# A change to a kernel

A Trainium2 kernel in Tile for eight cores. Each change is traced through the code before it is run; then its result is given, and at the end why.

## The inputs

From the reference program:

~~~python
kernel_name = 'mk_adj_resnorm_d4_adj_512_b93380'
~~~

The reference program's inputs, by name, type and shape, before any split over the cores:

~~~text
x: bfloat16 [2708, 512]
adj: bfloat16 [2708, 2708]
L0_gnn_W: bfloat16 [512, 512]
L0_gnn_b: bfloat16 [512]
L1_gnn_W_Q: bfloat16 [512, 512]
L1_gnn_W_K: bfloat16 [512, 512]
L1_gnn_W_V: bfloat16 [512, 512]
L2_gnn_Wq: bfloat16 [512, 512]
L2_gnn_bq: bfloat16 [512]
L2_gnn_Wk: bfloat16 [512, 512]
L2_gnn_bk: bfloat16 [512]
L2_gnn_Wv: bfloat16 [512, 512]
L2_gnn_bv: bfloat16 [512]
L3_gnn_W: bfloat16 [512, 512]
L3_gnn_b: bfloat16 [512]
~~~

## The kernel

This version passes the check below. Lines that stand in the diff are not repeated here, as marked.

~~~python
import math
from concourse import mybir
import concourse.bass as bass
from concourse.masks import make_identity
F32 = mybir.dt.float32
BF = mybir.dt.bfloat16
HF = mybir.dt.float16
ALU = mybir.AluOpType
ACTF = mybir.ActivationFunctionType
AX = mybir.AxisListType
N = 2708
D = 512
R = 8
L = 339
W = (128, 128, 83)
O = (0, 128, 256)
T = 3
W2 = W[2]
W2L = N - (R - 1) * L - O[2]
REM = N - 2 * R * 128
KU = (R, R, -(-REM // 128))
KT = sum(KU)
KBASE = (0, R, 2 * R)
KL = REM - (KU[2] - 1) * 128
CB = (0, R * 128, 2 * R * 128)
CW = (R * 128, R * 128, REM)
SL = D // R
ISQ = 1.0 / math.sqrt(D)
GROUPS = [list(range(8))]
MESH = ("core_a", "core_b", "hbm")
def input_shard_spec():
    return {
        "L0_gnn_W": (MESH, None),
        "L1_gnn_W_K": (MESH, None),
        "L2_gnn_Wk": (None, MESH),
        "L2_gnn_Wv": (MESH, None),
    }
def rows(k):
    return KL if k == KT - 1 else 128
def kernel(tc, ins, outs):
    nc = tc.nc
    adj, x, out = ins["adj"], ins["x"], outs[0]
    pid = nc.sync.partition_id()
    with (
        tc.sbuf_pool(name="cst", bufs=1) as cst,
        tc.sbuf_pool(name="big", bufs=1) as big,
        tc.sbuf_pool(name="wk", bufs=3) as wk,
        tc.tile_pool(name="dram", bufs=1, space=bass.MemoryType.DRAM) as dram,
        tc.psum_pool(name="tp", bufs=2) as tpp,
        tc.psum_pool(name="acc", bufs=2) as accp,
        tc.psum_pool(name="sps", bufs=4) as sp,
        tc.manual_schedule(),
    ):
        nc.scalar.preload_act_table_set("natural_log_exp_and_others")
        def load_w(key, name, tag):
            pool, bufs = (big, 3) if tag == "PT" else (cst, 1)
# ... lines 57 to 66 stand in the diff
            nc.sync.dma_start(out=A[:, t, :], in_=adj[bass.ds(row0 + O[t], 128), :])
        nc.sync.dma_start(out=A[0:W2L, 2, :], in_=adj[bass.ds(row0 + O[2], W2L), :])
        row4 = nc.s_assert_within(row0 + (O[2] + W2L) - 4 * (pid // 7), 0, N - (W2 - W2L),
# ... lines 70 to 77 stand in the diff
            r0, r1 = (0, 4) if h == 0 else (4, 7)
            nc.sync.dma_start(out=X[u][:, r0:r1, :], in_=xr[O[u]:O[u] + 128, r0:r1, :])
            if h == 1:
# ... lines 81 to 99 stand in the diff
            for i, key in enumerate(("L0_gnn_b", "L2_gnn_bv", "L3_gnn_b")):
                nc.sync.dma_start(out=bb[:, i, :], in_=ins[key].rearrange("(o d) -> o d", o=1).to_broadcast([128, D]))
        idb = cst.tile([128, 128], BF, name="idb")
        make_identity(nc, idb[:])
        idh = cst.tile([128, 128], HF, name="idh")
        nc.gpsimd.tensor_copy(idh[:], idb[:])
        idf = cst.tile([128, 128], F32, name="idf")
        nc.gpsimd.tensor_copy(idf[:], idb[:])
        ones = cst.tile([1, 128], BF, name="ones")
        nc.vector.memset(ones[:], 1.0)
        onesf = cst.tile([1, 128], F32, name="onesf")
        nc.vector.memset(onesf[:], 1.0)
# ... lines 112 to 118 stand in the diff
        nc.vector.memset(dg[:], 1.0)
        def spread(dst, src, pattern):
            with tc.collective(replica_groups=GROUPS, shared_outs=[dst], sems=1) as cc:
                inc = cc.remote_dma_broadcast_einops(dst, src, remote_sem=cc.sems[0], repeat=pattern)
                cc.wait_inc(cc.sems[0], inc, acquire=[dst])
# ... lines 124 to 130 stand in the diff
            n = SPLIT if t == 2 else N
            nc.vector.tensor_scalar(out=junk[0:w, 0:n], in0=A[0:w, t, 0:n], scalar1=1.0, scalar2=0.0, op0=ALU.mult,
                                    op1=ALU.add, accum_out=dg[0:w, t, 0:1])
            if n < N:
                nc.scalar.activation(junk[0:w, n:N], A[0:w, t, n:N], ACTF.Copy, accum_out=dg[0:w, t, 1:2])
                nc.vector.tensor_tensor(out=dg[0:w, t, 0:1], in0=dg[0:w, t, 0:1], in1=dg[0:w, t, 1:2], op=ALU.add)
        def pack_rest(t):
            w = W[t]
            nc.gpsimd.tensor_copy(Ar[0:w, t, 0:7 * W2].rearrange("p (r f) -> p r f", r=7),
                                  A[0:w, t, 0:7 * L].rearrange("p (r l) -> p r l", r=7)[:, :, O[2]:L])
            nc.gpsimd.tensor_copy(Ar[0:w, t, 7 * W2:REM], A[0:w, t, 7 * L + O[2]:N])
        def transpose_a(t, u, cp):
            w = W[t]
            ps = tpp.tile([128, R, 128], BF, name="tpA", tag="tp")
            for j in range(KU[u]):
                k = KBASE[u] + j
                m = rows(k)
                src = A[0:w, t, j * L + O[u]:j * L + O[u] + m] if u < 2 else Ar[0:w, t, j * 128:j * 128 + m]
                nc.tensor.transpose(ps[0:m, j, 0:w], src, idb[0:w, 0:w])
            full = KU[u] - (u == 2)
# ... lines 151 to 181 stand in the diff
        nc.sync.dma_start(out=disr[0:KL, KU[2] - 1:KU[2]],
# ... lines 183 to 197 stand in the diff
        for c in range(4):
            ps = accp.tile([128, D], BF, name="tpW", tag="acc")
# ... lines 200 to 217 stand in the diff
            for c in range(4):
                nc.vector.tensor_scalar(out=qb[:, c, :], in0=idb[:], scalar1=0.0, scalar2=qs[:, c:c + 1],
                                        op0=ALU.mult, op1=ALU.add)
        def g1_product():
            g["p"] = accp.tile([128, 4, SL], F32, name="gps", tag="acc")
            for m in range(4):
                for c in range(4):
                    nc.tensor.matmul(g["p"][:, m, :], lhsT=wqt[:, c, m * 128:(m + 1) * 128], rhs=wkt[:, c, :],
                                     start=(c == 0), stop=False)
                for c in range(4):
                    nc.tensor.matmul(g["p"][:, m, :], lhsT=qb[:, c, :], rhs=wkt[:, c, :], start=False, stop=(c == 3))
            nc.vector.tensor_reduce(out=gm[:, 0:1], in_=g["p"][:], op=ALU.max, axis=AX.XY, apply_absolute_value=True)
        def g1_max():
            g["m"] = accp.tile([128, 128], F32, name="mps", tag="acc")
            nc.tensor.matmul(g["m"][0:1, :], lhsT=gm[:, 0:1], rhs=idf[:], start=True, stop=True)
            nc.vector.tensor_reduce(out=gx[:], in_=g["m"][0:1, :], op=ALU.max, axis=AX.X)
            nc.vector.tensor_scalar(out=gx[:], in0=gx[:], scalar1=1e-30, scalar2=None, op0=ALU.max)
        def g1_scale():
# ... lines 236 to 243 stand in the diff
        def scale_x(k0, k1):
            for k in range(k0, k1):
                u = 0 if k < R else 1 if k < 2 * R else 2
                j, m = k - KBASE[u], rows(k)
                s = disg[0:m, j, u:u + 1] if u < 2 else disr[0:m, j:j + 1]
                nc.vector.tensor_scalar(out=X[u][0:m, j, :], in0=X[u][0:m, j, :], scalar1=s, scalar2=None,
                                        op0=ALU.mult)
        def xk(k, c):
            u = 0 if k < R else 1 if k < 2 * R else 2
            return X[u][0:rows(k), k - KBASE[u], c * 128:(c + 1) * 128]
        hps = [sp.tile([128, 256], F32, name="hps", tag="s") for c in range(4)]
        def hidden(k0, k1):
            for k in range(k0, k1):
                for c in range(4):
                    nc.tensor.matmul(hps[c][:], lhsT=xk(k, c), rhs=AT[0:rows(k), k, 0:256],
                                     start=(k == 0), stop=(k == KT - 1))
        scale_x(0, 4)
        hidden(0, 4)
        g1_mean()
        scale_x(4, 8)
        g1_product()
        scale_x(8, 10)
        hidden(4, 7)
        g1_max()
        scale_x(10, 12)
        hidden(7, 10)
        g1_scale()
        scale_x(12, KT)
        hidden(10, KT)
        res = []
        for t in range(T):
            r = wk.tile([128, D], F32, name="res")
            nc.vector.tensor_tensor(out=r[0:W[t], :], in0=xl[0:W[t], t, :], in1=bb[0:W[t], 0, :], op=ALU.add)
            res.append(r)
# ... lines 278 to 296 stand in the diff
            w = W[t]
            wp = w + w % 2
            ps = tpp.tile([128, 4, wp], HF, name="tpX", tag="tp")
            for c in range(4):
                nc.tensor.transpose(ps[:, c, 0:w], xs[layer][t][0:w, c * 128:(c + 1) * 128], idh[0:w, 0:w])
            ht = wk.tile([128, 4, w], HF, name="ht", tag=f"ht{t}", bufs=2)
            nc.scalar.copy(ht[:], ps[:, :, 0:w])
            hts[layer][t] = ht
        def project(ht, t, w):
            ps = accp.tile([128, D], F32, name="pj", tag="acc")
            for c in range(4):
                nc.tensor.matmul(ps[0:W[t], :], lhsT=ht[:, c, :], rhs=w(c), start=(c == 0), stop=(c == 3))
            return ps
        Hs, Vs, tts, vls = {}, {}, {}, {}
        def send_h(layer, u):
            H = big.tile([128, R, 4, W[u]], HF, name=f"H{layer}{u}", tag=f"H{u}")
            Hs[layer, u] = H
            spread(H[:], hts[layer][u][:], "R p c f -> S p R c f")
        def send_v(layer, u):
            if layer not in Vs:
                Vs[layer] = [big.tile([128, KU[i], D], BF, name=f"V{layer}{i}", tag=f"{'H' if layer == 3 else 'V'}{i}")
                             for i in range(T)]
            V, vl = Vs[layer], vls[layer, u]
            if u < 2:
                spread(V[u][:], vl[:], "R p f -> S p R f")
                return
            vd = dram.tile([R * W2, D], BF, name="vd")
            spread(vd[:], vl[0:W2, :], "R p f -> S (R p) f")
            n = (KU[2] - 1) * 128
            nc.sync.dma_start(out=V[2][:, 0:KU[2] - 1, :], in_=vd[0:n, :].rearrange("(k p) d -> p k d", p=128))
            nc.sync.dma_start(out=V[2][0:KL, KU[2] - 1, :], in_=vd[n:REM, :])
        G1 = cst.tile([128, 4, R, SL], HF, name="G1")
        G2 = cst.tile([128, 4, R, SL], BF, name="G2")
        crow = cst.tile([1, R, SL], BF, name="crow")
        packg = cst.tile([128, R, 9, SL], BF, name="packg")
        def left(layer, t):
            w, ht = W[t], hts[layer][t]
            ps = accp.tile([128, 4, w], F32, name="tt", tag="acc")
            for c in range(4):
                for k in range(4):
                    gk = (G1 if layer == 1 else G2)[:, k, 2 * c:2 * c + 2, :]
                    nc.tensor.matmul(ps[:, c, :], lhsT=gk, rhs=ht[:, k, :], start=(k == 0),
                                     stop=(k == 3 and layer == 1))
                if layer == 2:
                    nc.tensor.matmul(ps[:, c, :], lhsT=crow[:, 2 * c:2 * c + 2, :], rhs=ones[:, 0:w],
                                     start=False, stop=True)
            tt = wk.tile([128, 4, w], HF if layer == 1 else BF, name="tt", tag=f"tt{t}", bufs=1)
            nc.vector.tensor_scalar(out=tt[:], in0=ps[:], scalar1=1.0 if layer == 1 else ISQ / 2, scalar2=None,
                                    op0=ALU.mult)
            tts[layer, t] = tt
        def values(layer, t):
            w = W[t]
            ps = project(hts[layer][t], t, (lambda c: wv[:, c, :]) if layer == 1 else (lambda c: packg[:, :, c, :]))
            vl = wk.tile([128, D], BF, name="vl")
            if layer == 1:
                nc.scalar.copy(vl[0:w, :], ps[0:w, :])
            else:
                nc.vector.tensor_tensor(out=vl[0:w, :], in0=ps[0:w, :], in1=bb[0:w, 1, :], op=ALU.add)
            vls[layer, t] = vl
        def end0(t):
# ... lines 357 to 396 stand in the diff
            for c in range(4):
# ... lines 398 to 421 stand in the diff
                self.Pt = [wk.tile([128, N], BF, name="Pt") for t in range(T)]
                self.mx = [wk.tile([128, 6], F32, name="mx") for t in range(T)]
                self.nm = [wk.tile([128, T], F32, name="nm") for t in range(T)]
                self.sm = [wk.tile([128, T], F32, name="sm") for t in range(T)]
                self.fs = [wk.tile([128, T], F32, name="f") for t in range(T)]
                self.rss = [wk.tile([128, 5], F32, name="ss") for t in range(T)]
                self.PT = {}
            def scores(self, u, t):
                layer, w = self.layer, W[t]
                H, Pt, mx, nm, sm, fs = Hs[layer, u], self.Pt[t], self.mx[t], self.nm[t], self.sm[t], self.fs[t]
                S = big.tile([128, R * 128], F32, name="S", bufs=3)
                for g in range(2):
                    ps = sp.tile([128, 4, W[u]], F32, name="sps", tag="s")
                    for c in range(4):
                        nc.tensor.matmul(ps[0:w, :, :], lhsT=tts[layer, t][:, c, :], rhs=H[:, 4 * g:4 * g + 4, c, :],
                                         start=(c == 0), stop=(c == 3))
                    if u < 2:
                        src = ps[0:w, :, :]
                        if g == 0:
                            av = A[0:w, t, 0:4 * L].rearrange("p (r l) -> p r l", r=4)[:, :, O[u]:O[u] + 128]
                        else:
                            av = A[0:w, t, O[u] + 4 * L - 211:O[u] + 4 * L - 211 + 4 * L].rearrange(
                                "p (r l) -> p r l", r=4)[:, :, 211:L]
                        sv = S[0:w, g * 512:g * 512 + 512].rearrange("p (r f) -> p r f", r=4)
                    else:
                        c0 = g * 4 * W2
                        c1 = min(c0 + 4 * W2, REM)
                        src = ps[0:w, :, :].rearrange("p r f -> p (r f)")[:, 0:c1 - c0]
                        av = Ar[0:w, t, c0:c1]
                        sv = S[0:w, c0:c1]
                    nc.vector.tensor_tensor_reduce(
                        out=sv, in0=src, in1=av, scale=1.0 if layer == 1 else 2.0, scalar=-3.0e38,
# ... lines 454 to 462 stand in the diff
                                     scale=sc1[0:w, :] if layer == 1 else 1.0, accum_out=sm[0:w, u:u + 1])
            def rescale(self, t):
                w = W[t]
                for v in range(T - 1):
                    p = self.Pt[t][0:w, CB[v]:CB[v] + CW[v]]
                    nc.vector.tensor_scalar(out=p, in0=p, scalar1=self.fs[t][0:w, v:v + 1], scalar2=None, op0=ALU.mult)
            def total(self, t):
                w, ss = W[t], self.rss[t]
                nc.vector.tensor_tensor_reduce(out=ss[0:w, 0:T], in0=self.sm[t][0:w, :], in1=self.fs[t][0:w, :],
                                               scale=1.0, scalar=0.0, op0=ALU.mult, op1=ALU.add,
                                               accum_out=ss[0:w, 3:4])
                nc.vector.reciprocal(ss[0:w, 4:5], ss[0:w, 3:4])
            def transpose_p(self, t, u):
                w = W[t]
                if u == 0:
                    self.PT[t] = big.tile([128, KT, w], BF, name="PT", bufs=3)
                PT = self.PT[t]
                ps = tpp.tile([128, R, w + w % 2], BF, name="tpP", tag="tp")
                for j in range(KU[u]):
                    k = KBASE[u] + j
                    m = rows(k)
                    nc.tensor.transpose(ps[0:m, j, 0:w], self.Pt[t][0:w, k * 128:k * 128 + m], idb[0:w, 0:w])
                full = KU[u] - (u == 2)
                cp = act if u == 1 else dve
                cp(PT[:, KBASE[u]:KBASE[u] + full, :], ps[:, 0:full, 0:w])
                if u == 2:
                    act(PT[0:KL, KT - 1, :], ps[0:KL, full, 0:w])
            def apply(self, t, hooks):
                layer, w, V = self.layer, W[t], Vs[self.layer]
                pv = accp.tile([128, D], F32, name="pv", tag="acc")
                for k in range(KT):
                    u = 0 if k < R else 1 if k < 2 * R else 2
                    nc.tensor.matmul(pv[0:w, :], lhsT=self.PT[t][0:rows(k), k, :],
# ... lines 496 to 517 stand in the diff
                self.apply(1, {3: [lambda: tp(2, 1)], 7: [lambda: tp(2, 2), lambda: self.total(2)],
                               14: [lambda: transpose_x(nl, 0)], 17: [lambda: after(0)]})
                self.apply(2, {13: [lambda: transpose_x(nl, 1)], 16: [lambda: after(1)]})
        left(1, 0)
        values(1, 0)
        left(1, 1)
        values(1, 1)
        transpose_x(1, 2)
        send_h(1, 2)
        crp = accp.tile([128, SL], F32, name="crp", tag="acc")
        for c in range(4):
            nc.tensor.matmul(crp[0:1, :], lhsT=bqt[:, c:c + 1], rhs=wk2s[:, c, :], start=(c == 0), stop=(c == 3))
        act(pack[0:1, 8, :], crp[0:1, :])
        at = Attention(1)
        at.scores(0, 0)
        left(1, 2)
        values(1, 2)
        for u in range(T):
            send_v(1, u)
# ... lines 537 to 551 stand in the diff
        values(2, 0)
        left(2, 1)
        transpose_x(2, 2)
        send_h(2, 2)
        values(2, 1)
        at = Attention(2)
        at.scores(0, 0)
        at.scores(0, 1)
        left(2, 2)
        values(2, 2)
        for u in range(T):
            send_v(2, u)
        at.scores(1, 0)
        at.scores(1, 1)
        at.scores(0, 2)
        at.scores(2, 0)
# ... lines 568 to 591 stand in the diff
                                 rhs=V[u][0:rows(k), j, :], start=(k == 0), stop=(k == KT - 1))
        pool3(0, 0)
        transpose_x(3, 2)
# ... lines 595 to 615 stand in the diff
            base = (R - 1) * L + O[t]
            nc.sync.dma_start(out=out[base:base + w, :], in_=Og[t][0:w, R - 1, :])
~~~

## The check

Each version is built for the chip and then run in the instruction-level simulator with its race detector on. The run must end, and the outputs must be finite and agree with the reference within bounds. A version can fail by a data race, a semaphore race, a deadlock, NaN or inf, wrong values, a read of memory that it has not written, or a refusal by the build. The simulator fills memory that was never written with NaN and refuses most reads of bytes that still belong to an earlier tile. Tile gives a tile its slot at its first write; tiles of one tag take their slots in the order in which the code first writes them, while other ready work may be reordered; a deadlock over slots is found when the kernel is built.

## Change 1, to the kernel above

~~~diff
--- before.py
+++ after.py
@@ -57,10 +57,12 @@
             w = pool.tile([128, 4, D], BF, name=name, tag=tag, bufs=bufs)
             nc.sync.dma_start(out=w[:], in_=ins[key].rearrange("(c p) d -> p c d", p=128))
             return w
-        def load_s(key, name):
+        def load_s(eng, key, name):
             w = cst.tile([SL, D], BF, name=name)
-            nc.sync.dma_start(out=w[:], in_=ins[key][:, :])
+            eng.dma_start(out=w[:], in_=ins[key][:, :])
             return w
+        w0s = load_s(nc.scalar, "L0_gnn_W", "w0s")
+        wks = load_s(nc.scalar, "L1_gnn_W_K", "wks")
         A = big.tile([128, T, N], BF, name="A")
         row0 = pid * L
         for t in range(2):
@@ -70,8 +72,6 @@
                                   skip_runtime_bounds_check_because="core 7 is moved back by 4 rows")
         nc.sync.dma_start(out=A[W2L:W2, 2, :], in_=adj[bass.ds(row4, W2 - W2L), :])
         wq = load_w("L1_gnn_W_Q", "wq", "r0")
-        wks = load_s("L1_gnn_W_K", "wks")
-        w0s = load_s("L0_gnn_W", "w0s")
         X = [big.tile([128, KU[u], D], BF, name=f"X{u}", tag=f"V{u}") for u in range(T)]
         xr = x[0:R * L - L, :].rearrange("(r l) d -> l r d", l=L)
         def load_x(u, h):
@@ -81,19 +81,22 @@
                 b = 7 * L + O[u]
                 nc.sync.dma_start(out=X[u][:, 7, :], in_=x[b:b + 128, :])
         load_x(0, 0)
-        load_x(0, 1)
-        load_x(1, 0)
-        load_x(1, 1)
-        for r in range(R):
-            src, n, dst = r * L + O[2], (W2L if r == R - 1 else W2), r * W2
-            while n:
-                k, p = divmod(dst, 128)
-                m = min(n, 128 - p)
-                nc.sync.dma_start(out=X[2][p:p + m, k, :], in_=x[src:src + m, :])
-                src, dst, n = src + m, dst + m, n - m
         xl = big.tile([128, T, D], BF, name="xl")
         bb = cst.tile([128, 3, D], BF, name="bb")
+        def load_more(dis):
+            gate = dram.tile([1, T], F32, name="gate")
+            nc.sync.dma_start(out=gate[:], in_=dis[0:1, :])
+            load_x(0, 1)
+            load_x(1, 0)
+            load_x(1, 1)
         def load_rest():
+            for r in range(R):
+                src, n, dst = r * L + O[2], (W2L if r == R - 1 else W2), r * W2
+                while n:
+                    k, p = divmod(dst, 128)
+                    m = min(n, 128 - p)
+                    nc.sync.dma_start(out=X[2][p:p + m, k, :], in_=x[src:src + m, :])
+                    src, dst, n = src + m, dst + m, n - m
             nc.sync.dma_start(out=xl[:, 0:2, :], in_=x[bass.ds(row0, 256), :].rearrange("(t p) d -> p t d", p=128))
             nc.sync.dma_start(out=xl[0:W2L, 2, :], in_=x[bass.ds(row0 + O[2], W2L), :])
             nc.sync.dma_start(out=xl[W2L:W2, 2, :], in_=x[bass.ds(row4, W2 - W2L), :])
@@ -112,7 +115,8 @@
         eps = cst.tile([128, 2], F32, name="eps")
         nc.vector.memset(eps[:, 0:1], 1e-5)
         nc.vector.memset(eps[:, 1:2], 1e-8)
-        pack1 = cst.tile([128, 8 * SL + 2], BF, name="pack1")
+        w0t = cst.tile([128, 4, SL], BF, name="w0t")
+        pack1 = cst.tile([128, 4 * SL + 2], HF, name="pack1")
         pack = cst.tile([128, 9, SL], BF, name="pack")
         nc.vector.memset(pack[:, 8, :], 0.0)
         dg = cst.tile([128, T, 2], F32, name="dg")
@@ -124,7 +128,7 @@
         dve, act = nc.vector.tensor_copy, nc.scalar.copy
         Ar = big.tile([128, T, REM], BF, name="Ar")
         AT = big.tile([128, KT, L], BF, name="AT")
-        SPLIT = 1700
+        SPLIT = 1900
         def degree(t):
             w = W[t]
             junk = wk.tile([128, N], BF, name="junk", tag="Pt")
@@ -151,31 +155,41 @@
             cp(AT[:, KBASE[u]:KBASE[u] + full, O[t]:O[t] + w], ps[:, 0:full, 0:w])
             if u == 2:
                 cp(AT[0:KL, KT - 1, O[t]:O[t] + w], ps[0:KL, full, 0:w])
-        degree(0)
-        pack_rest(0)
-        transpose_a(0, 0, dve)
-        transpose_a(0, 1, act)
-        transpose_a(0, 2, act)
-        degree(1)
-        pack_rest(1)
-        transpose_a(1, 0, act)
-        transpose_a(1, 1, dve)
-        degree(2)
-        pack_rest(2)
+        def transpose_s(src, dst):
+            ps = accp.tile([128, 4, SL], BF, name="tpS", tag="acc")
+            for c in range(4):
+                nc.tensor.transpose(ps[:, c, :], src[:, c * 128:(c + 1) * 128], idb[0:SL, 0:SL])
+            nc.scalar.copy(dst, ps[:])
         dis = cst.tile([128, T], F32, name="dis")
         lnd = cst.tile([128, T], F32, name="lnd")
-        nc.scalar.activation(lnd[:], dg[:, :, 0], ACTF.Ln, bias=eps[:, 1:2])
-        nc.scalar.activation(dis[:], lnd[:], ACTF.Exp, scale=-0.5)
         disg = cst.tile([128, R, 2], F32, name="disg")
         disd = dram.tile([R, W2], F32, name="disd")
         disr = cst.tile([128, KU[2]], F32, name="disr")
-        with tc.collective(replica_groups=GROUPS, shared_outs=[disg[:], disd[:]], sems=2) as cc:
+        w0g = cst.tile([128, R, 4, SL], BF, name="w0g")
+        wkt = cst.tile([128, 4, SL], BF, name="wkt")
+        with tc.collective(replica_groups=GROUPS, shared_outs=[disg[:], disd[:], w0g[:]], sems=3) as cc:
+            transpose_s(w0s, w0t[:])
+            transpose_s(wks, wkt[:])
+            inc3 = cc.remote_dma_broadcast_einops(w0g[:], w0t[:], remote_sem=cc.sems[2], repeat="R p c f -> S p R c f")
+            degree(0)
+            pack_rest(0)
+            transpose_a(0, 0, dve)
+            transpose_a(0, 1, act)
+            transpose_a(0, 2, act)
+            degree(1)
+            pack_rest(1)
+            degree(2)
+            nc.scalar.activation(lnd[:], dg[:, :, 0], ACTF.Ln, bias=eps[:, 1:2])
+            nc.scalar.activation(dis[:], lnd[:], ACTF.Exp, scale=-0.5)
+            pack_rest(2)
             inc = cc.remote_dma_broadcast_einops(disg[:], dis[:, 0:2], remote_sem=cc.sems[0],
                                                  repeat="R p f -> S p R f")
             inc2 = cc.remote_dma_broadcast_einops(disd[:], dis[0:W2, 2:3], remote_sem=cc.sems[1],
                                                   repeat="R p f -> S R (p f)")
+            load_more(dis)
             cc.wait_inc(cc.sems[0], inc, acquire=[disg[:]])
             cc.wait_inc(cc.sems[1], inc2, acquire=[disd[:]])
+            cc.wait_inc(cc.sems[2], inc3, acquire=[w0g[:]])
         dflat = disd[:, :].rearrange("r p -> (r p)")
         nc.sync.dma_start(out=disr[:, 0:KU[2] - 1],
                           in_=dflat[0:(KU[2] - 1) * 128].rearrange("(k p) -> p k", p=128))
@@ -183,15 +197,17 @@
                           in_=dflat[(KU[2] - 1) * 128:REM].rearrange("(p k) -> p k", k=1))
         load_rest()
         wv = load_w("L1_gnn_W_V", "wv", "r2")
-        wvs = load_s("L2_gnn_Wv", "wvs")
+        wvs = load_s(nc.sync, "L2_gnn_Wv", "wvs")
         w2q = load_w("L2_gnn_Wq", "w2q", "PT")
         wk2s = cst.tile([128, 4, SL], BF, name="wk2s")
         nc.sync.dma_start(out=wk2s[:], in_=ins["L2_gnn_Wk"].rearrange("(c p) s -> p c s", p=128))
         bq4 = cst.tile([4, 128], BF, name="bq4")
         nc.sync.dma_start(out=bq4[:], in_=ins["L2_gnn_bq"].rearrange("(c p) -> c p", p=128))
+        transpose_a(1, 0, act)
+        transpose_a(1, 1, dve)
         transpose_a(1, 2, act)
         transpose_a(2, 0, dve)
-        transpose_a(2, 1, dve)
+        transpose_a(2, 1, act)
         transpose_a(2, 2, dve)
         wqt = big.tile([128, 4, D], BF, name="wqt", tag="PT", bufs=3)
         qs = cst.tile([128, 4], F32, name="qs")
@@ -200,18 +216,10 @@
             for r in range(4):
                 nc.tensor.transpose(ps[:, r * 128:(r + 1) * 128], wq[:, r, c * 128:(c + 1) * 128], idb[:])
             nc.scalar.activation(wqt[:, c, :], ps[:], ACTF.Copy, accum_out=qs[:, c:c + 1])
-        def transpose_s(src, dst):
-            ps = accp.tile([128, 4, SL], BF, name="tpS", tag="acc")
-            for c in range(4):
-                nc.tensor.transpose(ps[:, c, :], src[:, c * 128:(c + 1) * 128], idb[0:SL, 0:SL])
-            nc.scalar.copy(dst, ps[:])
-        wkt = cst.tile([128, 4, SL], BF, name="wkt")
-        transpose_s(wks, wkt[:])
-        transpose_s(w0s, pack1[:, 0:4 * SL].rearrange("p (c f) -> p c f", c=4))
-        qb = cst.tile([128, 4, 128], BF, name="qb")
+        qb = wk.tile([128, 4, 128], BF, name="qb", tag="vl")
         gm = cst.tile([128, 2], F32, name="gm")
         gx = cst.tile([1, 1], F32, name="gx")
-        pack1g = cst.tile([128, R, 8 * SL + 2], BF, name="pack1g")
+        pack1g = cst.tile([128, R, 4 * SL + 2], HF, name="pack1g")
         g = {}
         def g1_mean():
             nc.vector.tensor_scalar(out=qs[:], in0=qs[:], scalar1=-1.0 / D, scalar2=None, op0=ALU.mult)
@@ -236,8 +244,8 @@
             mps = g["m"]
             nc.tensor.matmul(mps[:, 0:1], lhsT=onesf[:], rhs=gx[:], start=True, stop=True)
             nc.vector.reciprocal(gm[:, 1:2], mps[:, 0:1])
-            nc.vector.tensor_copy(pack1[:, 8 * SL:8 * SL + 2].bitcast(F32), mps[:, 0:1])
-            nc.vector.tensor_scalar(out=pack1[:, 4 * SL:8 * SL].bitcast(HF),
+            nc.vector.tensor_copy(pack1[:, 4 * SL:4 * SL + 2].bitcast(F32), mps[:, 0:1])
+            nc.vector.tensor_scalar(out=pack1[:, 0:4 * SL],
                                     in0=g["p"][:].rearrange("p c f -> p (c f)"),
                                     scalar1=gm[:, 1:2], scalar2=None, op0=ALU.mult)
             spread(pack1g[:], pack1[:], "R p f -> S p R f")
@@ -278,19 +286,22 @@
         h0 = big.tile([128, 4, L], BF, name="h0")
         for c in range(4):
             (dve, act)[c % 2](h0[:, c, 0:256], hps[c][:])
-        def layernorm(xp, t, odt, name):
+        def layernorm(xp, t, odt, name, ebias=None):
             w = W[t]
             st = wk.tile([128, 6], F32, name="st")
             mv = wk.tile([128, 2], F32, name="mv")
             rs = wk.tile([128, 2], F32, name="rs")
             nc.vector.bn_stats(out=st[0:w, :], in_=xp[0:w, :])
             nc.vector.bn_aggr(out=mv[0:w, :], in_=st[0:w, :])
-            nc.scalar.activation(rs[0:w, 0:1], mv[0:w, 1:2], ACTF.Ln, bias=eps[0:w, 0:1])
+            nc.scalar.activation(rs[0:w, 0:1], mv[0:w, 1:2], ACTF.Ln,
+                                 bias=eps[0:w, 0:1] if ebias is None else ebias)
             nc.scalar.activation(rs[0:w, 1:2], rs[0:w, 0:1], ACTF.Exp, scale=-0.5)
-            xn = wk.tile([128, D], odt, name=name, tag="x", bufs=6)
-            nc.vector.tensor_scalar(out=xn[0:w, :], in0=xp[0:w, :], scalar1=mv[0:w, 0:1], scalar2=rs[0:w, 1:2],
-                                    op0=ALU.subtract, op1=ALU.mult)
-            return xn
+            def end():
+                xn = wk.tile([128, D], odt, name=name, tag="x", bufs=6)
+                nc.vector.tensor_scalar(out=xn[0:w, :], in0=xp[0:w, :], scalar1=mv[0:w, 0:1], scalar2=rs[0:w, 1:2],
+                                        op0=ALU.subtract, op1=ALU.mult)
+                return xn
+            return end
         xs = {1: {}, 2: {}, 3: {}}
         hts = {1: {}, 2: {}, 3: {}}
         def transpose_x(layer, t):
@@ -357,40 +368,48 @@
             w = W[t]
             ps = accp.tile([128, D], F32, name="y0", tag="acc")
             for c in range(4):
-                nc.tensor.matmul(ps[0:w, :], lhsT=h0[:, c, O[t]:O[t] + w], rhs=pack1g[:, :, c * SL:(c + 1) * SL],
+                nc.tensor.matmul(ps[0:w, :], lhsT=h0[:, c, O[t]:O[t] + w], rhs=w0g[:, :, c, :],
                                  start=(c == 0), stop=(c == 3))
-            xp = wk.tile([128, D], F32, name="xp")
+            xp = wk.tile([128, D], F32, name="xp", bufs=2)
             nc.vector.scalar_tensor_tensor(out=xp[0:w, :], in0=ps[0:w, :], scalar=dis[0:w, t:t + 1],
                                            in1=res[t][0:w, :], op0=ALU.mult, op1=ALU.add)
-            xs[1][t] = layernorm(xp, t, HF, "x1")
+            return xp
         hp2 = sp.tile([128, 4, W2], F32, name="hp2", tag="s")
         def hidden2(c):
             for k in range(KT):
                 nc.tensor.matmul(hp2[:, c, :], lhsT=xk(k, c), rhs=AT[0:rows(k), k, O[2]:L],
                                  start=(k == 0), stop=(k == KT - 1))
         hidden2(0)
-        end0(0)
-        end0(1)
+        xp0 = end0(0)
+        norm0 = layernorm(xp0, 0, HF, "x1")
+        xp1 = end0(1)
+        xs[1][0] = norm0()
         hidden2(1)
         hidden2(2)
         transpose_x(1, 0)
         send_h(1, 0)
+        xs[1][1] = layernorm(xp1, 1, HF, "x1")()
         hidden2(3)
-        dve(h0[:, :, O[2]:L], hp2[:])
+        act(h0[:, :, O[2]:L], hp2[:])
         transpose_x(1, 1)
         send_h(1, 1)
         smax = cst.tile([128, 2], F32, name="smax")
         ratio = cst.tile([128, R], F32, name="ratio")
-        srs = pack1g[:, :, 8 * SL:8 * SL + 2].bitcast(F32)
+        srs = pack1g[:, :, 4 * SL:4 * SL + 2].bitcast(F32)
         nc.vector.tensor_reduce(out=smax[:, 0:1], in_=srs, op=ALU.max, axis=AX.XY)
         sc1 = cst.tile([128, 1], F32, name="sc1")
+        nsc1 = cst.tile([128, 1], F32, name="nsc1")
         nc.vector.tensor_scalar(out=sc1[:], in0=smax[:, 0:1], scalar1=ISQ, scalar2=None, op0=ALU.mult)
+        nc.vector.tensor_scalar(out=nsc1[:], in0=smax[:, 0:1], scalar1=-ISQ, scalar2=None, op0=ALU.mult)
         nc.vector.reciprocal(smax[:, 1:2], smax[:, 0:1])
         nc.vector.tensor_scalar(out=ratio[:].unsqueeze(2), in0=srs, scalar1=smax[:, 1:2], scalar2=None, op0=ALU.mult)
         for r in range(R):
-            nc.vector.tensor_scalar(out=G1[:, :, r, :],
-                                    in0=pack1g[:, r, 4 * SL:8 * SL].bitcast(HF).rearrange("p (c f) -> p c f", c=4),
-                                    scalar1=ratio[:, r:r + 1], scalar2=None, op0=ALU.mult)
+            part = pack1g[:, r, 0:4 * SL].rearrange("p (c f) -> p c f", c=4)
+            if r % 2:
+                nc.scalar.activation(G1[:, :, r, :], part, ACTF.Copy, scale=ratio[:, r:r + 1])
+            else:
+                nc.vector.tensor_scalar(out=G1[:, :, r, :], in0=part, scalar1=ratio[:, r:r + 1], scalar2=None,
+                                        op0=ALU.mult)
         transpose_s(wvs, pack[:, 0:4, :])
         g2 = accp.tile([128, 4, SL], F32, name="g2", tag="acc")
         for m in range(4):
@@ -398,24 +417,34 @@
                 nc.tensor.matmul(g2[:, m, :], lhsT=w2q[:, c, m * 128:(m + 1) * 128], rhs=wk2s[:, c, :],
                                  start=(c == 0), stop=(c == 3))
         act(pack[:, 4:8, :], g2[:])
-        end0(2)
+        norm2 = layernorm(end0(2), 2, HF, "x1")
         bqp = tpp.tile([128, 4], BF, name="bqp", tag="tp")
         nc.tensor.transpose(bqp[:], bq4[:], idb[0:4, 0:4])
         bqt = cst.tile([128, 4], BF, name="bqt")
         act(bqt[:], bqp[:])
+        xs[1][2] = norm2()
         cnt = cst.tile([128, T], F32, name="cnt")
-        rdeg = cst.tile([128, T], F32, name="rdeg")
-        rdeg1 = cst.tile([128, T], F32, name="rdeg1")
-        def count():
-            nc.vector.memset(cnt[:], 1.0)
+        deg1 = cst.tile([128, T], F32, name="deg1")
+        dege = cst.tile([128, T], F32, name="dege")
+        cnt2 = cst.tile([128, T, 2], F32, name="cnt2")
+        nc.vector.memset(cnt2[:], 1.0)
+        db = big.tile([128, T, D], BF, name="db", tag="xl")
+        crs = {}
+        def count(t):
+            w = W[t]
+            for h in range(2):
+                junk = big.tile([128, N // 2], BF, name="S", bufs=3)
+                nc.vector.tensor_scalar(out=junk[0:w, :], in0=A[0:w, t, h * N // 2:(h + 1) * N // 2], scalar1=0.0,
+                                        scalar2=0.0, op0=ALU.not_equal, op1=ALU.add, accum_out=cnt2[0:w, t, h:h + 1])
+        def count_end():
+            nc.vector.tensor_tensor(out=cnt[:], in0=cnt2[:, :, 0], in1=cnt2[:, :, 1], op=ALU.add)
+            nc.vector.tensor_scalar(out=cnt[:], in0=cnt[:], scalar1=1.0, scalar2=None, op0=ALU.max)
+            nc.vector.tensor_scalar(out=deg1[:], in0=cnt[:], scalar1=1.0, scalar2=None, op0=ALU.add)
+            nc.vector.tensor_tensor(out=dege[:], in0=cnt[:], in1=cnt[:], op=ALU.mult)
+            nc.vector.tensor_scalar(out=dege[:], in0=dege[:], scalar1=1e-5, scalar2=None, op0=ALU.mult)
             for t in range(T):
-                w = W[t]
-                junk = wk.tile([128, N], BF, name="junk", tag="Pt")
-                nc.vector.tensor_scalar(out=junk[0:w, :], in0=A[0:w, t, :], scalar1=0.0, scalar2=0.0,
-                                        op0=ALU.not_equal, op1=ALU.add, accum_out=cnt[0:w, t:t + 1])
-            nc.vector.tensor_scalar(out=cnt[:], in0=cnt[:], scalar1=1.0, scalar2=None, op0=ALU.max)
-            nc.vector.reciprocal(rdeg[:], cnt[:])
-            nc.vector.tensor_scalar(out=rdeg1[:], in0=rdeg[:], scalar1=1.0, scalar2=None, op0=ALU.add)
+                nc.vector.tensor_scalar(out=db[:, t, :], in0=bb[:, 2, :], scalar1=cnt[:, t:t + 1], scalar2=None,
+                                        op0=ALU.mult)
         class Attention:
             def __init__(self, layer):
                 self.layer = layer
@@ -454,9 +483,10 @@
                         op0=ALU.mult if layer == 1 else ALU.add, op1=ALU.max,
                         accum_out=mx[0:w, 2 * u + g:2 * u + g + 1])
                 nu = nm[0:w, u:u + 1]
-                nc.vector.tensor_reduce(out=nu, in_=mx[0:w, 0:2 * u + 2], op=ALU.max, axis=AX.X, negate=True)
-                if layer == 1:
-                    nc.vector.tensor_scalar(out=nu, in0=nu, scalar1=sc1[0:w, :], scalar2=None, op0=ALU.mult)
+                neg = wk.tile([128, 6], F32, name="neg")
+                nc.vector.tensor_scalar(out=neg[0:w, 0:2 * u + 2], in0=mx[0:w, 0:2 * u + 2],
+                                        scalar1=nsc1[0:w, :] if layer == 1 else -1.0, scalar2=3.0e38, op0=ALU.mult,
+                                        op1=ALU.min, accum_out=nu)
                 if u == T - 1:
                     nc.scalar.activation(fs[0:w, :], nm[0:w, :], ACTF.Exp, bias=nu, scale=-1.0)
                 nc.scalar.activation(Pt[0:w, CB[u]:CB[u] + CW[u]], S[0:w, 0:CW[u]], ACTF.Exp, bias=nu,
@@ -496,22 +526,23 @@
                                      rhs=V[u][0:rows(k), k - KBASE[u], :], start=(k == 0), stop=(k == KT - 1))
                     for hook in hooks.get(k, ()):
                         hook()
-                xp = wk.tile([128, D], F32, name="xp")
+                xp = wk.tile([128, D], F32, name="xp", bufs=2)
                 nc.vector.scalar_tensor_tensor(out=xp[0:w, :], in0=pv[0:w, :], scalar=self.rss[t][0:w, 4:5],
                                                in1=xs[layer][t][0:w, :], op0=ALU.mult, op1=ALU.add)
-                xs[layer + 1][t] = layernorm(xp, t, HF, f"x{layer + 1}")
+                xs[layer + 1][t] = layernorm(xp, t, HF, f"x{layer + 1}")()
             def end_scores(self, first):
                 for u, t in first:
                     self.scores(u, t)
             def finish(self, after):
                 tp = self.transpose_p
                 tp(0, 0)
+                self.scores(2, 2)
                 tp(0, 1)
-                self.scores(2, 2)
+                self.rescale(1)
                 tp(0, 2)
                 self.total(0)
+                tp(1, 0)
                 self.rescale(2)
-                tp(1, 0)
                 self.apply(0, {5: [lambda: tp(1, 1)], 11: [lambda: tp(1, 2)], 17: [lambda: tp(2, 0)]})
                 self.total(1)
                 nl = self.layer + 1
@@ -537,15 +568,18 @@
         spread(packg[:], pack[:], "R p c f -> S p R c f")
         nc.gpsimd.tensor_copy(G2[:], packg[:, :, 4:8, :].rearrange("p r c f -> p c r f"))
         nc.gpsimd.tensor_copy(crow[:], packg[0:1, :, 8, :])
+        count(0)
         at.scores(0, 1)
+        count(1)
         at.scores(0, 2)
+        count(2)
         at.scores(1, 0)
+        count_end()
         at.scores(2, 0)
         at.scores(1, 1)
         at.rescale(0)
         at.scores(2, 1)
         at.scores(1, 2)
-        at.rescale(1)
         w3 = load_w("L3_gnn_W", "w3", "r0")
         at.finish(lambda t: send_h(2, t))
         left(2, 0)
@@ -568,24 +602,27 @@
         at.scores(1, 2)
         at.rescale(0)
         at.scores(2, 1)
-        count()
-        at.rescale(1)
-        cres = {}
+        dxs = {}
         def begin3(t):
             w = W[t]
             ps = project(hts[3][t], t, lambda c: w3[:, c, :])
             vl = wk.tile([128, D], BF, name="vl")
             act(vl[0:w, :], ps[0:w, :])
             vls[3, t] = vl
-            cr = wk.tile([128, D], F32, name="cr", tag="res")
-            nc.vector.scalar_tensor_tensor(out=cr[0:w, :], in0=ps[0:w, :], scalar=rdeg1[0:w, t:t + 1],
-                                           in1=bb[0:w, 2, :], op0=ALU.mult, op1=ALU.add)
-            cres[t] = cr
+            cr = wk.tile([128, D], BF, name="cr")
+            nc.vector.scalar_tensor_tensor(out=cr[0:w, :], in0=ps[0:w, :], scalar=deg1[0:w, t:t + 1],
+                                           in1=db[0:w, t, :], op0=ALU.mult, op1=ALU.add)
+            crs[t] = cr
+            dx = wk.tile([128, D], F32, name="dx", tag="res")
+            nc.scalar.activation(dx[0:w, :], xs[3][t][0:w, :], ACTF.Copy, scale=cnt[0:w, t:t + 1])
+            dxs[t] = dx
             send_v(3, t)
         at.finish(begin3)
         avs = [sp.tile([128, D], F32, name="av", tag="s") for t in range(T)]
         def pool3(u, t):
             w, V = W[t], Vs[3]
+            if u == 1:
+                nc.tensor.matmul(avs[t][0:w, :], lhsT=idb[0:w, 0:w], rhs=crs[t][0:w, :], start=False, stop=False)
             for j in range(KU[u]):
                 k = KBASE[u] + j
                 nc.tensor.matmul(avs[t][0:w, :], lhsT=AT[0:rows(k), k, O[t]:O[t] + w],
@@ -595,21 +632,20 @@
         pool3(0, 1)
         begin3(2)
         pool3(0, 2)
-        for t in range(T):
-            pool3(1, t)
-        for t in range(T):
-            pool3(2, t)
+        pool3(1, 0)
+        pool3(1, 1)
+        pool3(2, 0)
+        pool3(2, 1)
+        pool3(1, 2)
+        pool3(2, 2)
         Og = [big.tile([W[u], R, D], BF, name=f"O{u}", tag=f"V{u}") for u in range(T)]
         orr = out[0:(R - 1) * L, :].rearrange("(r l) d -> l r d", l=L)
         for t in range(T):
             w = W[t]
-            y = wk.tile([128, D], F32, name="y", tag="xp")
-            nc.vector.scalar_tensor_tensor(out=y[0:w, :], in0=avs[t][0:w, :], scalar=rdeg[0:w, t:t + 1],
-                                           in1=cres[t][0:w, :], op0=ALU.mult, op1=ALU.add)
-            xp = wk.tile([128, D], F32, name="xp")
-            nc.vector.scalar_tensor_tensor(out=xp[0:w, :], in0=y[0:w, :], scalar=0.0, in1=xs[3][t][0:w, :],
+            xp = wk.tile([128, D], F32, name="xp", bufs=2)
+            nc.vector.scalar_tensor_tensor(out=xp[0:w, :], in0=avs[t][0:w, :], scalar=0.0, in1=dxs[t][0:w, :],
                                            op0=ALU.max, op1=ALU.add)
-            o = layernorm(xp, t, BF, "xo")
+            o = layernorm(xp, t, BF, "xo", dege[0:w, t:t + 1])()
             spread(Og[t][:], o[0:w, :], "R p f -> S p R f")
             nc.sync.dma_start(out=orr[O[t]:O[t] + W[t], :, :], in_=Og[t][:, 0:R - 1, :])
             w = W2L if t == 2 else W[t]
~~~

### Trace

**Step 1. The hunks in order.**
- `load_s` takes an engine; `w0s` and `wks` load on the scalar queue before `A`.
- X loads are split: `load_x(0, 0)` stays, three go to `load_more` behind a DMA `gate` (dram), and the X[2] pieces go to `load_rest`.
- `pack1` and `pack1g` become HF with 258 columns; `w0t` and `w0g` are new; `SPLIT` becomes 1900.
- One collective with `sems=3` now encloses the degree work. The transposes of A for t=1 move after it.
- `qb` moves to wk tag "vl".
- `layernorm` returns `end` and takes `ebias`; `end0` returns `xp`; `xp` gets `bufs=2`.
- `G1` scaling alternates engines; `count` is split by half with junk in tag "S"; `db` takes tag "xl".
- The row maximum in `scores` goes through `neg` with `accum_out`.
- `finish` places `rescale(1)`; layer 3 is scaled by `cnt`, with `cr` added by matmul into `avs`.

**Step 2. Weights.** `w0s` is [64, 512] on partitions 0..63. `transpose_s` writes `ps[:, c, :]` for c = 0..3, each [128, 64] bf16, from `src[:, c*128:(c+1)*128]` with `idb[0:SL, 0:SL]`. Each run is 64 elements on a 4-byte boundary, so the pairwise transpose write lands straight. `idb` is made earlier, and `accp`, `act` and `dve` exist by then. `w0t` is fully written before the broadcast. `w0g[:, :, c, :]` is [128, 8, 64], 512 columns, the order the old `pack1g` slice gave.

**Step 3. The collective.** Could a remote write or wait be confused? Three destinations have `cc.sems[0]`, `[1]` and `[2]` separately, and each wait names its own `inc`. `w0g`, `disg` and `disd` have no earlier user in their bufs=1 pools. `w0g` is read only in `end0`, after `acquire=[w0g[:]]`. No semaphore collects two streams.

**Step 4. Could the gate hang?** `gate` reads `dis[0:1, :]`, three floats written by the Exp. That Exp needs `dg`, which needs A, whose loads precede the gate on sync. Nothing in `degree`, `pack_rest` or the t=0 transposes reads X. The first reader, `scale_x(0, 4)`, is later. `load_rest` still precedes `res`, `scale_x(12, KT)` and `hidden2`. No cycle. `dg` was set to 1.0 first, so rows 83..127 of column 2 are defined.

**Step 5. A moved transposes.** `transpose_a(1, 0..2)` and `(2, 0..2)` all stand before `hidden(0, 4)`, which reads columns 0:256 of AT. `pack_rest(2)` stands before `transpose_a(2, 2)`. All of AT that is read has its writer.

**Step 6. pack1.** Columns 0:256 hold HF products; 256:258 viewed as F32 start at byte 512, aligned. In `pack1g` a row is 516 bytes, so the F32 view steps 129 words. The bytes spread as raw data and only the F32 view reads that pair. `part` is `[:, r, 0:256]`, [128, 4, 64], matching `G1[:, :, r, :]`. The odd r go to ACT with a [128, 1] scale, an operand form the Trainium skill gives for ACTIVATE. r = 0, 1 and 7 are all written.

**Step 7. Slots.** "vl" has 3 slots: `qb`, then values (1,0), (1,1); (1,2) reuses `qb`'s slot, whose readers in `g1_product` are long past. "xp" with 2: xp0, xp1, then `end0(2)` takes xp0's slot after `norm0()`. "res": three `res` tiles are read in `end0`, then three `dx`. "x" has 6, so `x3` reuses `x1`, last read in layer 1's `apply`. "S" has 3: scores(0,0), two junk tiles, then scores(0,1) waits for the first Exp on ACT, which depends on nothing later. `db` waits for `xl`, last read into `res`. No slot cycle appears.

**Step 8. Space.** In bytes per partition, padded to 32: cst 46,880 (weights 11,264; bb 3,072; identities and ones 1,792; w0t, pack1, pack 2,208; w0g 4,096; wkt, wk2s 1,024; pack1g 4,128; G1, G2 8,192; crow 1,024; packg 9,216; bq4 256; small 608). big 117,248 (A 16,256; Ar 3,968; AT 14,944; V 24,576; xl 3,072; H 22,528; PT 16,896; S 12,288; h0 2,720). wk 47,872 (Pt 16,320; vl 3,072; x 6,144; res 6,144; xp 4,096; ht 5,440; tt 2,720; cr 3,072; small 864). The total is 212,000 against about 212,800. The earlier version adds to 211,840. It fits by about 800 bytes, barring an unseen reserve.

**Step 9. The row maximum.** Old: nu = -max(mx), times sc1. New: each mx times `nsc1` = -smax·ISQ, min with 3e38, and accumulated by min, which is -max(mx)·sc1. `smax` is at least 1e-30, so the sign holds. Does `accum_out` fold with op1? `degree` and `count` use op1 add the same way to form sums, so min folds as min. For u=0 two columns are read, for u=2 six, all written by then.

**Step 10. finish.** `rescale(1)` needs `fs` from scores(2, 1), issued before `finish` in both layers, and comes before `tp(1, 0)`. `rescale(2)` follows scores(2, 2) and precedes the hook `tp(2, 0)`. `rescale(0)` stays outside, before `tp(0, 0)`. Each Pt is rescaled once.

**Step 11. Layer 3 algebra.** The old form was relu(av/c + p(1+1/c) + b) + x. Times c it is relu(av + p(c+1) + b·c) + x·c. `deg1` is c+1, `db` is b·c, `dx` is x·c, and the variance grows by c², matched by `dege` = 1e-5·c². The normalised result is the same. `count` covers 0:1354 and 1354:2708; `cnt2` starts at 1.0, so unused rows give 2. `cr` in bf16 costs about 2^-9 relative, beside an output rounded to bf16.

**Step 12. The added matmul.** `pool3(0, t)` opens `avs[t]` with start at k=0. The identity matmul has `start=False` on the same w rows and 512 columns of a bank of its own, so it adds. `crs[2]` is written by `begin3(2)` before `pool3(1, 2)`. k=21 closes each group in `pool3(2, t)`. Order per t is 0, 1, 2.

**Step 13. layernorm halves.** `xs[1][0]`, `[1]` and `[2]` are each assigned before their `transpose_x`. `act(h0[..., O[2]:L])` precedes `end0(2)`. The last call passes `dege[0:w, t:t+1]`, written in `count_end` during layer 1.

**Step 14. Weighing.** No fault was found. The riskiest new access is the remote write and late read of `w0g`, closed by `cc.wait_inc(cc.sems[2], inc3, acquire=[w0g[:]])`. Residual doubt lies in the room of about 800 bytes and the rounding of `cr`. The forecast is that the version will pass.

Verdict before the run: it passes the check (chance of passing: 84 in 100).

### Result

The version produced NaN or inf.

~~~text
concourse.bass_interp.WorkerFailure: Worker process crashed during simulation: 7 (exit code 1)
Worker 7 raised bass_rust.NonfiniteError: pack1_153 has 128 nan elements, 0.3875968992248062%
~~~

## Trying a fix

The tile `pack1` has 128 × 258 = 33,024 HF elements. The message's 128 NaN elements are 0.3876 % of them, which fits one per partition. Columns 256:258 hold one F32, the maximum that `g1_scale` copies to all partitions. `spread(pack1g[:], pack1[:], ...)` reads them as two HF numbers. A low half of 0x7C01 to 0x7FFF, or with the sign bit set, is an fp16 NaN although the F32 is finite; worker 7's maximum very likely has such bits. The change from BF to HF set this off: BF makes NaN only from 0x7F81 up. Step 6 took the pair as raw data. A repair can give the maximum its own dtype. F32 tiles do so for any value: each product is at most about 1 in size, so no pair of HF products forms an F32 NaN. `pack1g` is retyped too.

~~~diff
--- before.py
+++ after.py
@@ -117,5 +117,5 @@
         nc.vector.memset(eps[:, 1:2], 1e-8)
         w0t = cst.tile([128, 4, SL], BF, name="w0t")
-        pack1 = cst.tile([128, 4 * SL + 2], HF, name="pack1")
+        pack1 = cst.tile([128, 2 * SL + 1], F32, name="pack1")
         pack = cst.tile([128, 9, SL], BF, name="pack")
         nc.vector.memset(pack[:, 8, :], 0.0)
@@ -220,5 +220,5 @@
         gm = cst.tile([128, 2], F32, name="gm")
         gx = cst.tile([1, 1], F32, name="gx")
-        pack1g = cst.tile([128, R, 4 * SL + 2], HF, name="pack1g")
+        pack1g = cst.tile([128, R, 2 * SL + 1], F32, name="pack1g")
         g = {}
         def g1_mean():
@@ -245,6 +245,6 @@
             nc.tensor.matmul(mps[:, 0:1], lhsT=onesf[:], rhs=gx[:], start=True, stop=True)
             nc.vector.reciprocal(gm[:, 1:2], mps[:, 0:1])
-            nc.vector.tensor_copy(pack1[:, 4 * SL:4 * SL + 2].bitcast(F32), mps[:, 0:1])
-            nc.vector.tensor_scalar(out=pack1[:, 0:4 * SL],
+            nc.vector.tensor_copy(pack1[:, 2 * SL:2 * SL + 1], mps[:, 0:1])
+            nc.vector.tensor_scalar(out=pack1[:, 0:2 * SL].bitcast(HF),
                                     in0=g["p"][:].rearrange("p c f -> p (c f)"),
                                     scalar1=gm[:, 1:2], scalar2=None, op0=ALU.mult)
@@ -396,5 +396,5 @@
         smax = cst.tile([128, 2], F32, name="smax")
         ratio = cst.tile([128, R], F32, name="ratio")
-        srs = pack1g[:, :, 4 * SL:4 * SL + 2].bitcast(F32)
+        srs = pack1g[:, :, 2 * SL:2 * SL + 1]
         nc.vector.tensor_reduce(out=smax[:, 0:1], in_=srs, op=ALU.max, axis=AX.XY)
         sc1 = cst.tile([128, 1], F32, name="sc1")
@@ -405,5 +405,5 @@
         nc.vector.tensor_scalar(out=ratio[:].unsqueeze(2), in0=srs, scalar1=smax[:, 1:2], scalar2=None, op0=ALU.mult)
         for r in range(R):
-            part = pack1g[:, r, 0:4 * SL].rearrange("p (c f) -> p c f", c=4)
+            part = pack1g[:, r, 0:2 * SL].bitcast(HF).rearrange("p (c f) -> p c f", c=4)
             if r % 2:
                 nc.scalar.activation(G1[:, :, r, :], part, ACTF.Copy, scale=ratio[:, r:r + 1])
~~~

The maximum is now sent as a finite F32, and the products' pairs stay far below the F32 NaN range. Rows keep 129 words, 516 bytes, so space, offsets and the broadcast's bytes do not change. The new risk is a bitcast from F32 to the narrower HF, where 128 elements must become 256; the printed code only bitcasts to equal or wider types. A later fault, in the attention or layer 3, may also have been hidden. Chance of passing: 82 in 100.

The patched version passed the check.

The run confirms that the `bitcast` from F32 to HF builds and that no later fault was hidden. The patch only quiets the check: rows keep the same 516 bytes, and the program computes what it did before (the patched version was not run on a chip). It gives up no overlap and no part of the change. The `pack1g` hunks were not tested alone.

## Why change 1 failed

The deciding rule is read from the message: its percentage counts the tile's HF elements, so the checker scanned `pack1` as HF. It tests each operand in the dtype of the view through which it is read, and `spread` reads `pack1[:]` without a bitcast, although the maximum is later read through an F32 view.

Before the change the declared dtype was BF. There a finite fp16 product cannot look like a NaN, and only the low half of the maximum could, in about 1 pattern in 256. The BF dtype protected the products fully and the maximum only in part.

On a chip nothing objects: the pair is only copied and then read through an F32 view.

The trace in hindsight. Step 6 went wrong. It said that the bytes "spread as raw data and only the F32 view reads that pair". That is true of the kernel's arithmetic, but it assumed that nothing else interprets the pair. The check lists NaN or inf as a failure, and the message shows that it looks at tiles on the way as well as at outputs.

The narrower exponent was the thing to weigh. Eight bits must be ones in a BF NaN, but five suffice in HF, so the chance for the low half rises to about 1 in 32 for each core's number. The patched version leaves no such chance for a finite maximum.

The declaration, the bitcast store and the read of `pack1[:]` without a bitcast, all printed, showed this risk. Which core's value would trip it was not printed. Step 14 ranked `w0g` as the riskiest access and did not weigh the retyped tile.

To carry over. When a change retypes a tile that carries bits of another dtype through `bitcast`, check whether an instruction or a DMA reads those bits without a bitcast and whether they can form a NaN or inf in that dtype, because this checker scans each operand in the dtype of the view that reads it. An fp32 word holding two finite fp16 values is safe; an fp16 tile holding an fp32 number is not, where that number is read through an fp16 view.
